# A change to a kernel

A Trainium2 kernel in raw Bass. Each change is traced through the code before it is run; then its result is given, and at the end why.

## The inputs

From the reference program:

~~~python
kernel_name = 'mk_gnn_ffn_d2_gnn_r8_99e1e2'
~~~

The reference program's inputs, by name, type and shape:

~~~text
x: float32 [1250, 512]
src: int32 [20000]
dst: int32 [20000]
L0_gnn_W: float32 [512, 1536]
L0_ffn_gate_w: float32 [512, 8]
L0_ffn_w1: float32 [8, 512, 256]
L0_ffn_w2: float32 [8, 256, 256]
L0_ffn_w3: float32 [8, 256, 512]
L0_ffn_n1: float32 [8, 256]
L0_ffn_n2: float32 [8, 256]
L1_gnn_W: float32 [512, 512]
L1_gnn_b: float32 [512]
L1_gnn_gamma: float32 [512]
L1_gnn_beta: float32 [512]
L1_ffn_w_gating: float32 [512, 6]
L1_ffn_gamma: float32 [512]
L1_ffn_w1: float32 [6, 512, 256]
L1_ffn_w2: float32 [6, 256, 512]
~~~

## The kernel

This version passes the check below. Parts that the changes do not touch are left out, as marked.

~~~python
import math
from contextlib import ExitStack
import concourse.bass as bass
from concourse import mybir
F32 = mybir.dt.float32
BF16 = mybir.dt.bfloat16
I32 = mybir.dt.int32
U32 = mybir.dt.uint32
U16 = mybir.dt.uint16
ALU = mybir.AluOpType
ACT = mybir.ActivationFunctionType
X_AXIS = mybir.AxisListType.X
N, E = 1250, 20000
P, T = 125, 10
D, C = 512, 4
HEADS, DH = 8, 64
EP, ET = 125, 160
HALF = N // 2
# ... lines 19 to 24 left out
WIDE, NOWHERE = 516, 1000000
SHARES = ((0, 112), (112, P))
PROJECTED_AT = ((6, 8), (8, 10), (10, 13), (13, 15), (15, 17), (17, 20), (20, 22), (22, 24), (24, 26), (26, 28))
QKV_PIECES = ((0, 4 * P), (4 * P, 8 * P), (8 * P, N))
# ... lines 29 to 36 left out
PARTS = 3
TM = 128
AHEAD = 3
# ... lines 40 to 43 left out
MT0 = (K0 * N + E0 * (TM - 1)) // TM
LEAST_TILES = -(-K0 * N // TM)
E1, H1 = 6, 256
MT1 = (N + E1 * (TM - 1)) // TM
# ... lines 48 to 53 left out
assert E == EP * ET and N == P * T and MT0 % LANES == 0
assert 2 * EP < 2 ** FIELD and 2 * THIRD < N <= 3 * THIRD and GEN_WIN * EP < 2 ** SHIFT and ET % GEN_WIN == 0
AGGREGATED = ((0, 4), (4, 8), (8, 10))
AT_ONCE = 2
TPIECES = ((0, 4), (4, 8), (8, 10))
KPIECES = ((0, 417), (417, 834), (834, N))
# ... lines 60 to 64 left out
ZEROED = E0 * CAP // TM + MT0 - K0 * N // TM
STATS_AT, ROWS_AT, LOGITS_AT, RANKS_AT = 5, 6, 7, 8
RING = []
for _u in range(UNITS):
    RING += [(_u, _b) for _b in range(BLOCKS)]
    if _u >= ROWS_AT and (_u - ROWS_AT) % PAIRS == 0:
        RING.append(("row", (_u - ROWS_AT) // PAIRS))
RING.append(("row", T - 1))
# ... lines 73 to 81 left out
def gnn_moe_kernel(nc, x, src, dst, L0_gnn_W, L0_ffn_gate_w, L0_ffn_w1, L0_ffn_w2, L0_ffn_w3,
                   L0_ffn_n1, L0_ffn_n2, L1_gnn_W, L1_gnn_b, L1_gnn_gamma, L1_gnn_beta,
                   L1_ffn_w_gating, L1_ffn_gamma, L1_ffn_w1, L1_ffn_w2, out):
    counts_d = nc.dram_tensor("counts_d", (N, N), F32).ap()
    planes_d = nc.dram_tensor("planes_d", (N, N), F32).ap()
    logs_d = nc.dram_tensor("logs_d", (N, N), F32).ap()
    slots0_d = nc.dram_tensor("slots0_d", (ZEROED * TM, WIDE), F32).ap()
    x_d = nc.dram_tensor("x_d", (N, WIDE), F32).ap()
    with ExitStack() as ctx:
# ... lines 91 to 94 left out
        X = sb("X", [P, T, D])
        XN = sb("XN", [P, T, D])
        XT = sb("XT", [128, C, N])
        R_W = sb("R_W", [128, 6144])
        R_B = sb("R_B", [128, 22500])
# ... lines 100 to 103 left out
        LNB = [R_B[0:P, 10000 + 1264 * b:10000 + 1264 * b + N] for b in range(2)]
        SC = [[R_A[0:P, 1250 * (2 * b + h):1250 * (2 * b + h) + N] for h in range(2)] for b in range(2)]
        PT = [R_W[0:P, 2 * N * b:2 * N * b + 2 * N].rearrange("p (j n) -> p j n", j=2 * T) for b in range(2)]
        OT = [R_W[:, 4 * N + P * b:4 * N + P * b + P] for b in range(2)]
        oh_src = R_B[0:EP, 10000:10000 + SLOTS * 210].bitcast(BF16).rearrange("p (g n) -> p g n", g=SLOTS)
        oh_half = R_B[0:EP, 10000:10000 + GROUP * 313].bitcast(BF16).rearrange("p (g n) -> p g n", g=GROUP)
        oh_dst = R_B[0:EP, 12500:12500 + SLOTS * P // 2].bitcast(BF16).rearrange("p (g n) -> p g n", g=SLOTS)
        iota_src = R_B[0:EP, 13000:13000 + 314].bitcast(U16)[:, 0:HALF]
        iota_dst = R_B[0:EP, 13320:13320 + 64].bitcast(U16)[:, 0:P]
        raw_idx = R_B[0:80, 13400:13900].bitcast(I32).rearrange("p (k e) -> p k e", k=2)
        idx_f = R_B[0:80, 13900:14400].rearrange("p (k e) -> p k e", k=2)
        span_diag = R_B[0:80, 15150:15470].rearrange("p (k q) -> p k q", k=4)
        span_tmp = R_B[0:T, 15500:15500 + 5 * ET].rearrange("p (k t) -> p k t", k=5)
        packed = R_A[0:P, 0:HALF].bitcast(I32)
        unpacked = R_A[0:P, 650:650 + N].bitcast(I32)
        CT = R_A[0:P, 1900:1900 + N]
        CT_b = R_A[0:P, 1900:1900 + N // 2].bitcast(BF16)
        ident_b = R_B[0:P, 17520:17584].bitcast(BF16)[:, 0:P]
        stage = [R_A[0:P, o:o + N].rearrange("p (i n) -> p i n", i=T) for o in (5650, 3150)]
        idxT = R_B[0:EP, 11700:11700 + 5 * ET].rearrange("p (k t) -> p k t", k=5)
        span_next = R_B[0:T, 16300:16300 + 4 * ET].rearrange("p (k t) -> p k t", k=4)
        win = R_B[0:EP, 14400:14400 + 3 * GEN_WIN].rearrange("p (k t) -> p k t", k=3)
        zero_rows = R_B[:, 17000:17000 + WIDE]
        ln_stage = [R_B[0:P, o:o + N].rearrange("p (i n) -> p i n", i=T) for o in (17600, 20200)]
        sumCT = R_B[0:P, 18900:18900 + N]
        W1E = R_B[:, 0:8192].rearrange("p (e n) -> p e n", e=E0)
        W2E = R_B[:, 8192:12288].rearrange("p (e n) -> p e n", e=E0)
        W3E = R_B[:, 14308:22500].rearrange("p (e n) -> p e n", e=E0)
        N1B = R_W[:, 0:2048]
        N2B = R_W[:, 2048:4096]
        WG = R_W[:, 4096:6144].rearrange("p (c n) -> p c n", c=C)
        def ring(off, width, n):
            return [R_A[:, off + width * k:off + width * k + width] for k in range(n)]
        rowsA, rowsAT, hid1, norm1, norm1T = (ring(0, 512, 3), ring(1536, 512, 2), ring(2560, 256, 2),
                                              ring(3072, 256, 3), ring(3840, 256, 2))
        hid2, norm2, norm2T, madeA = ring(4352, 256, 2), ring(4864, 256, 2), ring(5376, 256, 2), ring(5888, 512, 3)
        rows1, rows1T, act1, act1T = ring(0, WIDE, 3), ring(1548, 512, 2), ring(2572, 256, 2), ring(3084, 256, 2)
# ... lines 141 to 155 stand in the diff
        W2B = R_B[:, 12544:18688].rearrange("p (e n) -> p e n", e=E1)
        EARLY_GATHERS = 4
        rows = [R_B[0:P, WIDE * n:WIDE * n + WIDE] if n < K0 * EARLY_GATHERS else
                R_A[0:P, WIDE * (n - K0 * EARLY_GATHERS):WIDE * (n - K0 * EARLY_GATHERS) + WIDE] for n in range(K0 * T)]
        scaled = [R_W[0:P, WIDE * i:WIDE * i + WIDE] for i in range(7)] +\
                 [R_B[0:P, 20224 + WIDE * k:20224 + WIDE * k + WIDE] for k in range(3)]
        count_rows = [R_B[0:P, 14308 + N * k:14308 + N * k + N] for k in range(5)]
        plane_rows = [R_B[0:P, 20558:20558 + N], R_A[0:P, 5000:5000 + N]]
        ident = sb("ident", [128, 128])
        tiny = sb("tiny", [128, 1])
        zeros_b = sb("zeros_b", [1, 640], BF16)
        tile_off = sb("tile_off", [128, T])
        bounds = sb("bounds", [80, 4])
        spans = sb("spans", [T, 8])
        ctl_f = sb("ctl_f", [1, 32])
        ctl = sb("ctl", [1, 32], I32)
        deg_in = sb("deg_in", [P, T])
        deg_part = sb("deg_part", [P, T])
        deg_out = sb("deg_out", [P, T])
        has_edge = sb("has_edge", [P, T])
        inv_in = sb("inv_in", [P, T])
        out_max = sb("out_max", [P, T])
        neg_max = sb("neg_max", [P, 4])
        den = sb("den", [P, 4])
        rden = sb("rden", [P, 4])
        stats = sb("stats", [128, T, 6])
        mv = sb("mv", [128, T, 2])
        rstd = sb("rstd", [128, T])
        half_pow = sb("half_pow", [128, T])
        before = sb("before", [128, 128])
        ones = sb("ones", [128, 128])
        gate_w = sb("gate_w", [128, C, 8])
        logits = R_A[0:P, 6900:6980].rearrange("p (a b) -> p a b", a=10)
        top = R_A[0:P, 6980:7060].rearrange("p (a b) -> p a b", a=10)
        top_i = R_A[0:P, 7060:7140].bitcast(U32).rearrange("p (a b) -> p a b", a=10)
# ... lines 191 to 195 left out
        cnt_i = sb("cnt_i", [128, 8], I32)
        owner = R_B[0:1, 12288:12288 + 8 * MT0].rearrange("p (t e) -> p t e", e=8)
        owner_f = sb("owner_f", [1, MT0])
        owner_i = sb("owner_i", [1, MT0], I32)
        slot_f = sb("slot_f", [P, 2, T])
        slot = sb("slot", [P, 2, T], I32)
# ... lines 202 to 204 left out
        used_i = sb("used_i", [1, 1], I32)
        rms = sb("rms", [128, LANES])
        ps = ctx.enter_context(nc.psum_tensor("ps", [128, 8 * 512], F32))
        def bank(b, rows=128, cols=512, off=0):
            return ps[0:rows, 512 * b + off:512 * b + off + cols]
        def small_bank(b, n):
            return bank(b, P, 64 * n).bitcast(BF16).rearrange("p (i n) -> p i n", i=n)
        XR = [R_B[0:P, 13056:13056 + WIDE], R_W[0:P, 5250:5250 + WIDE], R_B[0:P, 13572:13572 + WIDE]]
# ... lines 213 to 226 left out
        token = sb("token", [128, MT1], I32)
        base_f = sb("base_f", [1, MT0])
        base_i = sb("base_i", [1, MT0], I32)
        names = """x_in edges_in w_in wq_in wg_in consts zero_made zeros_out idx_step idx_turned
# ... lines 231 to 235 left out
            picked log_taken rank_taken count_made rows_out0 rows_out1 rows_out2 slot_made gate_step
            gate_exp xs_in0 xs_in1 xs_in2 xs_turned xs_moved h1_made g1_made ss_made rms_made n1_made
            h1_turned h1_moved h2_made g2_made ss2_made rms2_made h2_scaled n2_made h2_turned h2_moved
            y_made y_moved y_stored counts_in0 counts_in1 counts_in2 logs_out0 logs_out1
            vec_in hs_made hs_first hs_left hs_second hs_third agg_made agt_moved hg_made hg_biased hg_stat hg_rstd hg_shift hg_gelu gate_sums
# ... lines 241 to 245 left out
        row_moved = [sem(f"row_moved{k}") for k in range(T)]
        def S(n):
            return s[n]
# ... lines 249 to 257 left out
        def scattered_by(i):
            return rows_out[i % 3] if i < EARLY_ROWS else row_moved[i]
        def gathered(i):
            return 16 * K0 * (1 if i < EARLY_ROWS else 2)
        @block.sync
        def _(sp):
# ... lines 264 to 270 left out
            def load_qkv(part, done):
                sp.dma_start(Wqkv[:, :, part * D:part * D + D],
                             L0_gnn_W[:, part * D:part * D + D].rearrange("(c p) n -> p c n", c=C)).then_inc(done, 16)
# ... lines 274 to 279 left out
            def move(dest, source, done):
                for a, z in SHARES:
                    sp.dma_start(dest[a:z], source[a:z]).then_inc(done, 16)
# ... lines 283 to 285 left out
            def zero_tiles(k):
                a, z = 9 * k, min(9 * k + 9, ZEROED)
                sp.dma_start(slots0_d[a * TM:z * TM, :].rearrange("(t p) d -> p t d", p=TM),
                             zero_rows.unsqueeze(1).to_broadcast([TM, z - a, WIDE])).then_inc(S("zeros_out"), 16)
            for b in range(T):
# ... lines 291 to 293 left out
                move(counts_d[:, b * P:b * P + P].rearrange("(i p) d -> p i d", p=P), stage[b % 2], counts_out[b % 2])
                sp.wait_ge(S("ln_masked"), b + 1)
                move(logs_d[:, b * P:b * P + P].rearrange("(i p) d -> p i d", p=P), ln_stage[b % 2], logs_out[b % 2])
            def load_logs(i):
                if i > 1:
                    sp.wait_ge(S("z_made"), 6 * PAIRS * (i - 1))
                move(LNB[i % 2], logs_d[i * P:i * P + P, :], logs_in[i % 2])
# ... lines 301 to 309 left out
            def load_counts_of(tiles):
                for i in tiles:
# ... lines 312 to 314 left out
                    move(count_rows[i % 5], counts_d[i * P:i * P + P, :], count_rows_in[i % 5])
            def store_planes(tiles):
                for i in tiles:
                    sp.wait_ge(S("planes_made"), i + 1)
                    above_zero(sp, S("planes_out"), 32 * i)
                    move(planes_d[i * P:i * P + P, :], plane_rows[i % 2], S("planes_out"))
# ... lines 321 to 351 left out
            base = {}
            def load_rows0(t):
                above_zero(sp, S("xs_turned"), t - 2)
                base[t] = sp.value_load(base_i[0:1, t:t + 1], min_val=0, max_val=(ZEROED - 1) * TM)
                sp.dma_start(rowsA[t % 3], slots0_d[bass.ds(base[t], TM), 0:D]).then_inc(xs_in[t % 3], 16)
# ... lines 357 to 367 left out
            load_w1e(6)
            sp.wait_ge(S("s_made"), 6 * (9 * PAIRS + 3))
            load_w1e(7)
            load_w2e(0)
            sp.wait_ge(S("slot_made"), 1)
            for k in range(3):
                sp.wait_ge(rows_out[k], 16 * K0 * len(range(k, EARLY_ROWS, 3)))
            sp.wait_ge(S("p_turned"), BLOCKS * (UNITS - 1))
            for t in range(3):
                load_rows0(t)
            sp.wait_ge(S("s_made"), 6 * UNITS)
            load_w1e(4)
            sp.wait_ge(S("z_made"), 6 * UNITS)
            for e in (1, 2, 3, 6, 7):
                load_w2e(e)
            sp.wait_ge(S("o_made"), UNITS - 1)
            load_norm(L0_ffn_n1, N1B, S("nrm_in"))
            sp.wait_ge(S("o_made"), UNITS)
            load_norm(L0_ffn_n2, N2B, S("gam_in"))
            def load_counts(i):
                if i == 0:
                    sp.wait_ge(S("log_made"), T)
                    sp.dma_start(gate_w[:, :, 0:E1], L1_ffn_w_gating.rearrange("(c p) n -> p c n", c=C))\
                      .then_inc(S("gate_in"), 16)
                move(counts_of[i], planes_d[i * P:i * P + P, :], S(f"counts_in{i // C}"))
            def store_rows0(t):
                sp.wait_ge(S("y_moved"), t + 1)
                above_zero(sp, S("y_stored"), 16 * t)
                sp.dma_start(slots0_d[bass.ds(base[t], TM), 0:D], madeA[t % 3]).then_inc(S("y_stored"), 16)
            for t in range(3, MT0 + 2):
                if t == EARLY_TILES:
                    sp.wait_ge(S("slot_made"), 3)
                    for i in range(EARLY_ROWS, T):
                        sp.wait_ge(row_moved[i], 16 * K0)
                if t < MT0:
# ... lines 403 to 408 stand in the diff
                if t > 5:
                    store_rows0(t - 6)
# ... lines 411 to 419 stand in the diff
            sp.wait_ge(S("rows_added"), K0 * T)
            for e in range(E1):
                sp.dma_start(W1B[:, e, :].rearrange("p (c n) -> p c n", c=C),
                             L1_ffn_w1[e].rearrange("(c p) n -> p c n", c=C)).then_inc(S("w1b_in"), 16)
            def keep_rows(i):
                sp.wait_ge(S("xn_made"), 2 * T + i + 1)
                move(x_d[P * i:P * i + P, 0:D], X[:, i, :], S("x_kept"))
            for i in range(KEPT_AHEAD):
                keep_rows(i)
            sp.wait_ge(S("agg_made"), C * len(AGGREGATED))
            for e in range(E1):
                sp.dma_start(W2B[:, e, :].rearrange("p (c n) -> p c n", c=2),
                             L1_ffn_w2[e].rearrange("(c p) n -> p c n", c=2)).then_inc(S("w2b_in"), 16)
            for i in range(KEPT_AHEAD, T):
                keep_rows(i)
            def load_rows1(t):
                above_zero(sp, S("z_turned"), t - 2)
                above_zero(sp, S("token_made"), t - 2)
                first = sp.value_load(base_i[0:1, t:t + 1], min_val=0, max_val=(ZEROED - 1) * TM)
                sp.dma_start(rows1[t % 3], slots0_d[bass.ds(first, TM), :]).then_inc(xs_in[t % 3], 16)
            sp.wait_ge(S("slot1_made"), 1)
            sp.wait_ge(S("rows1_out"), 16 * EARLY_UNIT_ROWS)
            for t in range(EARLY_UNITS):
                load_rows1(t)
            sp.wait_ge(S("gate1_made"), 1)
            move(x_d.rearrange("(i p) w -> p i w", p=P)[:, :, D:WIDE], gate_rows, S("x_kept"))
            sp.wait_ge(S("slot1_made"), 3)
            for i in range(EARLY_UNIT_ROWS, T):
                sp.wait_ge(row_moved[i], gathered(i) + 16)
            for t in range(EARLY_UNITS, 3):
                load_rows1(t)
            for t in range(3, MT1):
                load_rows1(t)
            for k in range(3):
                sp.wait_ge(rows_out[k], SCATTERED0[k] + 16 * len(range(k, MT1, 3)))
        @block.tensor
        def _(pe):
            pe.wait_ge(S("consts"), 1)
            pe.wait_ge(S("idx_step"), 2)
            for k in range(2):
                for r in range(2):
                    ins = pe.transpose(bank(6, EP, 80, (2 * k + r) * 80), idx_f[:, k, EP * r:EP * r + EP],
                                       ident[0:80, 0:80])
            ins.then_inc(S("idx_turned"), 1)
            pe.wait_ge(S("diag_made"), 4)
            pe.matmul(bank(4, T, 320), ones[0:80, 0:T], span_diag.rearrange("p k q -> p (k q)"),
                      start=True, stop=True).then_inc(S("span_sums"), 1)
            def count_tile(b, k, first, last):
                return pe.matmul(bank(b % 2, P, THIRD), oh_dst[:, k, :], oh_src[:, k, 0:THIRD], start=first,
                                 stop=last, skip_group_check=True)
            def count_halves(k, first, last):
                pe.matmul(bank(0, P, 512), oh_dst[:, k, :], oh_half[:, k, 0:512], start=first, stop=last,
                          skip_group_check=True)
                return pe.matmul(bank(1, P, HALF - 512), oh_dst[:, k, :], oh_half[:, k, 512:HALF],
# ... lines 474 to 495 left out
            def project(n):
# ... lines 497 to 511 left out
                if 2 <= n < 26:
                    m = n - 2
                    part, j, (a, z) = 1 - m // 12, m % 4, QKV_PIECES[m // 4 % 3]
                    w = part * D + j * 128
# ... lines 516 to 518 left out
                else:
                    i = n if n < 2 else n - 24
                    for c in range(C):
                        ins = pe.matmul(b[0:P, :], XT[:, c, i * P:i * P + P], Wqkv[:, c, 2 * D:3 * D],
# ... lines 523 to 556 left out
            all_hold = pe.value_load(ctl[0:1, T:T + 1], min_val=0, max_val=1)
            def attention_and_after(planes):
                pe.wait_ge(S("ct_moved"), 3 * T)
                pe.wait_ge(S("qkv_moved"), 32)
                def release_ring(n):
# ... lines 562 to 564 left out
                    if u == "row":
# ... lines 566 to 619 left out
                def turn_normed_row(i):
                    n = RING_AT[("row", i)]
# ... lines 622 to 676 left out
                def turn_tile(t):
# ... lines 678 to 681 left out
                    expert[t] = pe.value_load(owner_i[0:1, t:t + 1], min_val=0, max_val=E0 - 1)
# ... lines 683 to 706 left out
                def third_product(t):
# ... lines 708 to 711 left out
                    product(6 + t % 2, norm2T[t % 2], W3E, expert[t], 2, D).then_inc(S("y_made"), 1)
# ... lines 713 to 746 left out
                turn_second(2)
                third_product(1)
                turn_first(4)
                third_product(2)
                second_product(4)
                turn_tile(6)
                turn_tile(7)
                turn_first(5)
                turn_second(3)
                first_product(6)
                second_product(5)
                turn_second(4)
                third_product(3)
                third_product(4)
                for t in range(7, MT0 + 2):
                    if t <= MT0:
                        turn_first(t - 1)
                    if t < MT0:
                        first_product(t)
                    turn_second(t - 2)
                    if t + 1 < MT0:
                        turn_tile(t + 1)
                    if t <= MT0:
                        second_product(t - 1)
                    third_product(t - 2)
                pe.wait_ge(S("y_moved"), MT0)
                pe.wait_ge(S("gate_in"), 32)
                for c in range(C):
                    ins = pe.matmul(bank(2, 128, E1), ones[:, :], gate_w[:, c, 0:E1], start=c == 0, stop=c == C - 1)
                ins.then_inc(S("gate_sums"), 1)
                def keep_busy(n):
                    for _ in range(n):
                        pe.matmul(bank(0, 128, 128), ident[:, :], ones[:, :], start=True, stop=True)
                keep_busy(BUSY_AHEAD)
                pe.wait_ge(row_moved[0], gathered(0))
                keep_busy(BUSY_GATHERED)
# ... lines 783 to 795 stand in the diff
                            for c in range(C):
                                ins = aggregate(i, k, c, n, C * n + c)
                                if i == T - 1 and k == PARTS - 1:
                                    ins.then_inc(S("agg_made"), 1)
                def aggregate_rest(n, c):
                    g = C * n + c
                    pe.wait_ge(S("agt_moved"), g + 1 if g < 2 else C * AT_ONCE + g - 1)
                    for i in range(T):
                        for k in range(PARTS):
                            ins = aggregate(i, k, c, AT_ONCE + n, g % 2)
                    ins.then_inc(S("agg_made"), 1)
                def project_tile(j):
                    piece = [a <= j < z for a, z in AGGREGATED].index(True)
                    pe.wait_ge(S("agt_moved"), C * piece + C)
                    above_zero(pe, S("hg_biased"), j - 1)
                    for c in range(C):
                        ins = pe.matmul(bank(2 + j % 2, P), AGT[:, c, j * P:j * P + P], WG[:, c, :],
                                        start=c == 0, stop=c == C - 1)
                    ins.then_inc(S("hg_made"), 1)
                pe.wait_ge(S("wg_in"), 32)
                def turn_unit(i):
                    if i == 0:
                        pe.wait_ge(S("agt_moved"), C * AT_ONCE)
                    pe.wait_ge(S("xn_made"), 2 * T + i + 1)
                    above_zero(pe, S("xt_moved"), 2 * T + i - 1 if i > 1 else 2 * T)
                    for c in range(C):
                        ins = pe.transpose(bank(4 + i % 2, 128, P, c * P), X[:, i, c * 128:c * 128 + 128], ident[0:P, 0:P])
                    ins.then_inc(S("xt_turned"), 1)
                def copies(rows):
                    return rows.unsqueeze(1).to_broadcast([rows.shape[0], COPIES, rows.shape[1]])
                def copies_bank(b, rows, n):
                    return bank(b, rows, COPIES * n).rearrange("p (w n) -> p w n", w=COPIES)
                def route_unit(i):
                    if i == 0:
                        pe.wait_ge(S("gate_step"), 2)
# ... lines 831 to 836 left out
                def rank_base():
                    pe.wait_ge(S("agt_moved"), C * len(AGGREGATED))
# ... lines 839 to 845 left out
                def rank_unit(i):
                    if i and i != EARLY_UNIT_ROWS:
                        rank_rest(i - 1)
                    if i == EARLY_UNIT_ROWS:
                        pe.wait_ge(S("gate_step"), 3)
# ... lines 851 to 854 left out
                def turn_rows1(t):
# ... lines 856 to 861 left out
                    expert1[t] = pe.value_load(owner_i[0:1, t:t + 1], min_val=0, max_val=E1 - 1)
# ... lines 863 to 879 left out
                def output_product(t):
# ... lines 881 to 887 left out
                    product(6 + t % 2, act1T[t % 2], W2B, expert1[t], 2, D).then_inc(S("yy_made"), 1)
# ... lines 889 to 954 left out
            with pe.If(all_hold):
                pe.nop().then_inc(S("slots_free"), SLOTS)
                rest_ahead()
                for b in range(T):
                    pieces = list(range(*PROJECTED_AT[b]))
                    for part, (first, last) in enumerate(WINDOW_PARTS):
                        if part < len(pieces):
                            project(pieces[part])
                        window_part(b, first, last)
                        if b and part == 1:
# ... lines 965 to 990 left out
        def _(act):
# ... lines 992 to 1018 left out
            def move_projected(n):
                b = bank(5 + n % 3)
                act.wait_ge(S("qkv_made"), n + 1)
                if 2 <= n < 26:
                    m = n - 2
                    part, j, (a, z) = 1 - m // 12, m % 4, QKV_PIECES[m // 4 % 3]
                    if part:
# ... lines 1026 to 1047 left out
            all_hold = act.value_load(ctl[0:1, T:T + 1], min_val=0, max_val=1)
# ... lines 1049 to 1091 left out
            def move_normed_row(i):
                n = RING_AT[("row", i)]
# ... lines 1094 to 1171 left out
            for t in range(7, MT0 + 2):
# ... lines 1173 to 1181 left out
                if t == MT0:
                    act.wait_ge(S("gate_step"), 1)
                    act.activation(gates[:, 0, :], gates[:, 0, :], ACT.Exp).then_inc(S("gate_exp"), 1)
            def first_part(i):
                act.wait_ge(S("hs_made"), i + 1)
                act.activation(HP[i][0], HS[i % 3], ACT.Copy).then_inc(S("hs_first"), 1)
            def second_part(i):
                act.wait_ge(S("hs_left"), i + 1)
                act.activation(HP[i][1], HS[i % 3], ACT.Copy).then_inc(S("hs_second"), 1)
# ... lines 1191 to 1193 left out
            def move_aggregate(n, c):
                a, z = (P * i for i in AGGREGATED[n])
                act.wait_ge(S("agg_made"), C * n + c + 1)
# ... lines 1197 to 1201 left out
            def hidden_gelu(j):
                act.wait_ge(S("hg_shift"), j + 1)
                act.activation(HG[j % 4], HG[j % 4], ACT.Gelu).then_inc(S("hg_gelu"), 1)
            def weights_by_gamma():
                act.wait_ge(S("gam_in"), 32)
                act.wait_ge(S("w1b_in"), 16 * E1)
                for c in range(C):
                    part = W1B[:, :, H1 * c:H1 * c + H1]
                    act.activation(part, part, ACT.Copy, scale=GAM1[:, c:c + 1]).then_inc(S("xg_made"), 1)
            def unit_rows(i):
                act.wait_ge(S("ln_rstd"), 3 * T + i + 1)
                act.activation(scaled[i][:, 0:D], X[:, i, :], ACT.Identity, bias=shift[0:P, i:i + 1],
# ... lines 1214 to 1292 left out
        def _(pool):
            c = [0]
            def link(ins):
                c[0] += 1
                ins.then_inc(S("pool_chain"), 1)
                pool.wait_ge(S("pool_chain"), c[0])
            pool.memset(zero_rows[:, 0:D], 0.0)
            pool.iota(zero_rows[:, D:WIDE].bitcast(I32), [[0, WIDE - D]], base=NOWHERE, channel_multiplier=0)\
# ... lines 1301 to 1305 left out
            link(pool.iota(tile_off[:, :], [[P, T]], base=0, channel_multiplier=0,
                           allow_small_or_imprecise_dtypes=True))
            pool.iota(iota_src, [[1, HALF]], base=0, channel_multiplier=0)
            pool.iota(iota_dst, [[1, P]], base=0, channel_multiplier=0)
            pool.iota(iota8[:, :], [[1, 8]], base=0, channel_multiplier=0, allow_small_or_imprecise_dtypes=True)
            pool.iota(iotaT[:, :], [[1, MT0]], base=0, channel_multiplier=0, allow_small_or_imprecise_dtypes=True)
            pool.iota(span_tmp[:, 0, :], [[1, 2], [2, 80]], base=0, channel_multiplier=0,
                      allow_small_or_imprecise_dtypes=True)
            pool.iota(span_tmp[:, 1, :], [[1, 2], [2, 80]], base=int(BIG), channel_multiplier=0,
                      allow_small_or_imprecise_dtypes=True)
            pool.memset(span_next, 1.0)
            link(pool.iota(spans[:, 0:2], [[P, 2]], base=0, channel_multiplier=P,
                           allow_small_or_imprecise_dtypes=True))
            link(pool.affine_select(out=before[:, :], in_=ones[:, :], compare_op=ALU.is_gt, fill=0.0, base=0,
                                    pattern=[[1, 128]], channel_multiplier=-1))
            pool.affine_select(out=before[:, :], in_=before[:, :], compare_op=ALU.not_equal, fill=1.0, base=-125,
                               pattern=[[0, 128]], channel_multiplier=1)
            link(pool.iota(counted[:, 0, :], [[CAP, 8]], base=0, channel_multiplier=0,
                           allow_small_or_imprecise_dtypes=True))
            pool.affine_select(out=ident[:, :], in_=ident[:, :], compare_op=ALU.not_equal, fill=1.0, base=0,
                               pattern=[[-1, 128]], channel_multiplier=1).then_inc(S("consts"), 1)
# ... lines 1327 to 1357 left out
            for k in range(3):
                ins = pool.iota(XR[k][:, D:WIDE].bitcast(I32), [[0, WIDE - D]], base=NOWHERE, channel_multiplier=0)
# ... lines 1360 to 1365 left out
            def split_counts(i):
                pool.wait_ge(count_rows_in[i % 5], 32 * (i // 5) + 48)
                above_zero(pool, S("planes_out"), 32 * (i - 1))
                row = plane_rows[i % 2]
                high, low = (row.bitcast(BF16)[:, N * k:N * k + N] for k in range(2))
                link(pool.tensor_scalar(row, count_rows[i % 5], -127.5, ROUNDER, ALU.add, ALU.add))
                link(pool.tensor_scalar(high, row, ROUNDER, None, ALU.subtract))
# ... lines 1373 to 1375 left out
                if i < T // 2:
                    split_counts(2 * i)
                    split_counts(2 * i + 1)
                if i == T - 2:
                    inverse_degrees()
                masks_of(i)
                slot_words(i)
                slots_of(i)
                if i == 0:
                    pool.wait_ge(S("zeros_out"), 16 * T)
                if i < T - 2:
                    for k in range(K0):
                        scatter_row(i, k)
            def inverse_rms(k, squares, n, made):
                pool.wait_ge(squares, n)
                pool.tensor_tensor(rms[:, k:k + 1], ssum[:, k:k + 1], half_pow[:, 0:1], ALU.pow).then_inc(made, 1)
            scatter_row(T - 2, 0)
            scatter_row(T - 2, 1)
            rstd_tile(S("ln_stat"), 2 * T, T - 1, 1.0, S("ln_rstd"))
            inverse_rms(0, S("ss_made"), 1, S("rms_made"))
            inverse_rms(0, S("ss_made"), 2, S("rms_made"))
            masks_of(T - 1)
            slot_words(T - 1)
            slots_of(T - 1)
            inverse_rms(0, S("ss_made"), 3, S("rms_made"))
            inverse_rms(1, S("ss2_made"), 1, S("rms2_made"))
            scatter_row(T - 1, 0)
            scatter_row(T - 1, 1)
            inverse_rms(1, S("ss2_made"), 2, S("rms2_made"))
            inverse_rms(0, S("ss_made"), 4, S("rms_made"))
            inverse_rms(1, S("ss2_made"), 3, S("rms2_made"))
            inverse_rms(0, S("ss_made"), 5, S("rms_made"))
            inverse_rms(1, S("ss2_made"), 4, S("rms2_made"))
            inverse_rms(0, S("ss_made"), 6, S("rms_made"))
            inverse_rms(1, S("ss2_made"), 5, S("rms2_made"))
# ... lines 1411 to 1422 stand in the diff
                for k in range(K0):
                    pool.indirect_dma_start(rows[K0 * i + k], None, slots0_d,
                                            bass.IndirectOffsetOnAxis(ap=slot[:, k, i:i + 1], axis=0))\
                        .then_inc(row_moved[i], 16)
            def row_root(i):
                rstd_tile(S("ln_stat"), 2 * T + i + 1, i, out_max[:, i:i + 1], S("ln_rstd"))
            for i in range(AHEAD):
# ... lines 1430 to 1440 stand in the diff
                rstd_tile(S("hg_stat"), j + 1, j, 1.0, S("hg_rstd"))
            def unit_root(j):
                r = rstd[0:P, j:j + 1]
                pool.wait_ge(S("ln_stat"), 3 * T + j + 1)
                link(pool.tensor_scalar(r, mv[0:P, j, 1:2], 1.0 + LN_EPS, LN_EPS * LN_EPS, ALU.mult, ALU.add))
                link(pool.tensor_tensor(r, r, half_pow[0:P, 0:1], ALU.pow))
                pool.tensor_scalar(shift[0:P, j:j + 1], mv[0:P, j, 0:1], r, -1.0, ALU.mult, ALU.mult)\
                    .then_inc(S("ln_rstd"), 1)
# ... lines 1449 to 1457 stand in the diff
            link(pool.memset(ones_b, 1.0))
            for i in range(T):
                pool.wait_ge(row_moved[i], gathered(i))
            def scatter_unit(i):
                pool.wait_ge(S("slot1_ready"), i + 1)
                pool.wait_ge(S("xg_made"), C + i + 1)
                pool.indirect_dma_start(slots0_d, bass.IndirectOffsetOnAxis(ap=slot[:, 0, i:i + 1], axis=0),
                                        scaled[i], None)\
                    .then_inc(S("rows1_out") if i < EARLY_UNIT_ROWS else row_moved[i], 16)
            hidden_root(0)
            hidden_root(1)
            hidden_root(2)
            unit_root(0)
            hidden_root(3)
            hidden_root(4)
            hidden_root(5)
            hidden_root(6)
            unit_root(1)
            unit_root(2)
            hidden_root(7)
# ... lines 1478 to 1483 stand in the diff
            unit_root(6)
            unit_root(7)
            hidden_root(8)
            scatter_unit(3)
            scatter_unit(4)
            scatter_unit(5)
            hidden_root(9)
            scatter_unit(6)
            scatter_unit(7)
            unit_root(8)
            unit_root(9)
            logit_roots()
            scatter_unit(8)
            scatter_unit(9)
            def gather_kept(t):
                pool.wait_ge(S("token_made"), t + 1)
                above_zero(pool, S("yy_moved"), t - 2)
                pool.indirect_dma_start(kept1[t % 3], None, x_d,
                                        bass.IndirectOffsetOnAxis(ap=token[:, t:t + 1], axis=0),
                                        bounds_check=N - 1, oob_is_err=False).then_inc(row_moved[t % 3], 16)
            def scatter_made(t):
                pool.wait_ge(S("yy_moved"), t + 1)
                pool.indirect_dma_start(out, bass.IndirectOffsetOnAxis(ap=token[:, t:t + 1], axis=0),
                                        made1[t % 3], None, bounds_check=N - 1, oob_is_err=False)\
                    .then_inc(rows_out[t % 3], 16)
            pool.wait_ge(S("x_kept"), 32 * (T + 1))
            for t in range(MT1 + 2):
                if t < MT1:
                    gather_kept(t)
                if t >= 2:
                    scatter_made(t - 2)
        @block.vector
        def _(dve):
            c = [0]
            def link(ins):
                c[0] += 1
                ins.then_inc(S("dve_chain"), 1)
                dve.wait_ge(S("dve_chain"), c[0])
# ... lines 1522 to 1606 left out
            all_hold = dve.value_load(ctl[0:1, T:T + 1], min_val=0, max_val=1)
            def unpack(b, source_sem, source_n):
# ... lines 1609 to 1614 left out
                dve.tensor_scalar(unpacked[:, 2 * THIRD:N], packed[:, 0:N - 2 * THIRD], 2 * FIELD, None,
# ... lines 1616 to 1624 left out
            def make_window(b, start, tiles, made, n):
                off = tile_off[0:EP, bass.ds(b, 1)] if not isinstance(b, int) else tile_off[0:EP, b:b + 1]
                dve.tensor_scalar(win[:, 0, 0:tiles], idxT[:, 1, bass.ds(start, tiles)], off, None, ALU.subtract)
                dve.tensor_copy(win[:, 1:3, 0:tiles], idxT[:, 2:4, bass.ds(start, tiles)]).then_inc(made, 1)
# ... lines 1629 to 1634 left out
            def open_window(b):
                start = dve.value_load(ctl[0:1, b:b + 1], min_val=0, max_val=ET - WIN)
# ... lines 1637 to 1653 left out
            with dve.Else():
                NW = ET // GEN_WIN
                dve.tensor_scalar(idxT[:, 4, :], node, float(HALF), None, ALU.is_ge).then_inc(S("gen_fold"), 1)
                dve.wait_ge(S("gen_fold"), 1)
                dve.scalar_tensor_tensor(idxT[:, 2, :], idxT[:, 4, :], -float(HALF), node, ALU.mult, ALU.add)\
# ... lines 1659 to 1663 left out
                def general_block(b, k):
                    for w in range(NW):
# ... lines 1666 to 1668 left out
                        for w0 in range(0, GEN_WIN, GROUP):
                            for t in range(GROUP):
                                dve.wait_ge(S("gen_free"), b * ET + w * GEN_WIN + (w0 + t + 1))
                                hot_tile(t, w0 + t, oh_half, HALF).then_inc(S("gen_hot"), 1)
# ... lines 1673 to 1677 left out
                        gstep(dve.tensor_copy(packed, ps[0:P, 0:HALF]), 1)
                        gstep(dve.tensor_scalar(unpacked[:, 0:HALF], packed, 2 ** SHIFT - 1, None, ALU.bitwise_and), 2)
                        gstep(dve.tensor_scalar(unpacked[:, HALF:N], packed, SHIFT, None, ALU.logical_shift_right), 3)
# ... lines 1681 to 1737 left out
            def normed_row(i):
                dve.wait_ge(S("ln_rstd"), T + i + 1)
                above_zero(dve, rows_out[i % 3], 16 * K0 * (i // 3))
                dve.tensor_scalar(XR[i % 3][:, 0:D], X[:, i, :], mv[0:P, i, 0:1], rstd[0:P, i:i + 1],
# ... lines 1742 to 1764 left out
            def early_owners(tiles, own, made):
                of, first = owner_f[:, 0:tiles], base_f[:, 0:tiles]
                link(dve.tensor_tensor(own, iotaT[:, 0:tiles].unsqueeze(2).to_broadcast([1, tiles, 8]),
                                       cnt[0:1, 2:3, :].to_broadcast([1, tiles, 8]), ALU.is_ge))
                link(dve.tensor_reduce(of, own, X_AXIS, ALU.add))
                link(dve.tensor_copy(owner_i[:, 0:tiles], of))
                link(dve.tensor_tensor(own, own, cnt[0:1, 3:4, :].to_broadcast([1, tiles, 8]), ALU.mult))
                link(dve.tensor_reduce(first, own, X_AXIS, ALU.add))
                link(dve.tensor_tensor(first, first, iotaT[:, 0:tiles], ALU.add))
                dve.tensor_scalar(base_i[:, 0:tiles], first, float(TM), None, ALU.mult).then_inc(made, 1)
            def early_done(tiles):
                link(dve.tensor_scalar(ahead, ahead, float(tiles), None, ALU.min))
# ... lines 1777 to 1791 left out
            def rest_passed(first, tiles):
                rest, of = owner[:, 0:tiles - first, :], owner_f[:, first:tiles]
                link(dve.tensor_tensor(rest, iotaT[:, 0:tiles - first].unsqueeze(2).to_broadcast([1, tiles - first, 8]),
                                       cnt[0:1, 2:3, :].to_broadcast([1, tiles - first, 8]), ALU.is_ge))
                link(dve.tensor_reduce(of, rest, X_AXIS, ALU.add))
            def rest_owners(first, tiles, experts):
                of = owner_f[:, first:tiles]
                link(dve.tensor_scalar(of, of, float(experts - 1), None, ALU.min))
                link(dve.tensor_copy(owner_i[:, first:tiles], of))
            def rest_shifts(first, tiles):
                rest, base = owner[:, 0:tiles - first, :], base_f[:, first:tiles]
                link(dve.tensor_tensor(rest, rest, cnt[0:1, 3:4, :].to_broadcast([1, tiles - first, 8]), ALU.mult))
                link(dve.tensor_reduce(base, rest, X_AXIS, ALU.add))
            def rest_bases(first, tiles, made):
                base = base_f[:, first:tiles]
                link(dve.scalar_tensor_tensor(base, iotaT[:, 0:tiles - first], taken[:, 0:1], base, ALU.add, ALU.add))
                dve.tensor_scalar(base_i[:, first:tiles], base, float(TM), None, ALU.mult).then_inc(made, 1)
# ... lines 1809 to 1847 left out
            def first_squares(t):
                if t == EARLY_TILES:
                    dve.wait_ge(S("slot_made"), 3)
                hidden_of[t] = dve.value_load(owner_i[0:1, t:t + 1], min_val=0, max_val=E0 - 1) * H0
# ... lines 1852 to 1931 left out
            for t in range(7, MT0 + 3):
# ... lines 1933 to 1942 left out
                if t == 7:
                    link(dve.tensor_scalar(used_i[:, :], ahead[:, 7:8], 16.0, 16.0 * EARLY_TILES, ALU.mult, ALU.add))
                    dve.tensor_tensor(gates[:, 0, :], top0[:, :, 1], top0[:, :, 0], ALU.subtract)\
                       .then_inc(S("gate_step"), 1)
            dve.wait_ge(S("gate_sums"), 1)
            dve.scalar_tensor_tensor(gate_w[:, :, 0:E1], bank(2, 128, E1).unsqueeze(1).to_broadcast([128, C, E1]),
                                     -1.0 / D, gate_w[:, :, 0:E1], ALU.mult, ALU.add).then_inc(S("gate_step"), 1)
            def add_rows(i, n, gate, nth):
                dve.scalar_tensor_tensor(X[:, i, :], rows[n][:, 0:D], gate, X[:, i, :],
# ... lines 1952 to 1957 left out
            def left_of_first(i):
                dve.wait_ge(S("hs_first"), i + 1)
                dve.tensor_tensor(HS[i % 3], HS[i % 3], HP[i][0], ALU.subtract).then_inc(S("hs_left"), 1)
            def third_part(i):
                dve.wait_ge(S("hs_second"), i + 1)
                dve.tensor_tensor(HP[i][2], HS[i % 3], HP[i][1], ALU.subtract).then_inc(S("hs_third"), 1)
            for i in range(T):
                dve.wait_ge(row_moved[i], gathered(i))
# ... lines 1966 to 1985 left out
            def add_bias(j):
# ... lines 1987 to 1989 left out
                dve.scalar_tensor_tensor(HG[j % 4], bank(2 + j % 2, P), inv_in[:, j:j + 1], BIAS[0:P, :],
                                         ALU.mult, ALU.add).then_inc(S("hg_biased"), 1)
            def hidden_stats(j):
                dve.wait_ge(S("hg_biased"), j + 1)
                link(dve.bn_stats(stats[0:P, j, :], HG[j % 4]))
                dve.bn_aggr(mv[0:P, j, :], stats[0:P, j, :]).then_inc(S("hg_stat"), 1)
            def centre_rows(j):
                dve.wait_ge(S("hg_stat"), j + 1)
                made_by["centre", j] = mark(
                    dve.scalar_tensor_tensor(HG[j % 4], HG[j % 4], mv[0:P, j, 0:1], GAMMA[0:P, :],
                                             ALU.subtract, ALU.mult))
            def shift_rows(j):
                dve.wait_ge(S("dve_chain"), made_by["centre", j])
                dve.wait_ge(S("hg_rstd"), j + 1)
                dve.scalar_tensor_tensor(HG[j % 4], HG[j % 4], rstd[0:P, j:j + 1], BETA[0:P, :],
                                         ALU.mult, ALU.add).then_inc(S("hg_shift"), 1)
            def add_layer(j):
                dve.wait_ge(S("hg_gelu"), j + 1)
                dve.tensor_tensor(X[:, j, :], X[:, j, :], HG[j % 4], ALU.add).then_inc(S("xn_made"), 1)
# ... lines 2009 to 2035 left out
            def early_units():
                dve.wait_ge(S("count_made"), 3)
                dve.tensor_scalar(cnt_i[0:1, :], bank(1, 1, 8), 0.0, None, ALU.add).then_inc(S("gate_step"), 1)
                dve.wait_ge(S("gate_step"), 3)
# ... lines 2040 to 2045 left out
            def gate_parts():
# ... lines 2047 to 2054 left out
                dve.tensor_copy(gate_rows, gates[:, 0, :].unsqueeze(2).to_broadcast([P, T, WIDE - D]))\
# ... lines 2056 to 2179 left out
            def take_tokens(t):
                dve.wait_ge(xs_in[t % 3], 16 * G0 + 16 * (t // 3) + 16)
                dve.tensor_copy(token[:, t:t + 1], rows1[t % 3][:, D:D + 1].bitcast(I32)).then_inc(S("token_made"), 1)
            def add_kept(t):
                dve.wait_ge(S("yy_made"), t + 1)
                dve.wait_ge(row_moved[t % 3], 16 * K0 + 16 * (t // 3) + 16)
                if t > 2:
                    dve.wait_ge(rows_out[t % 3], SCATTERED0[t % 3] + 16 * (t // 3))
                dve.scalar_tensor_tensor(made1[t % 3], bank(6 + t % 2), kept1[t % 3][:, D:D + 1],
                                         kept1[t % 3][:, 0:D], ALU.mult, ALU.add).then_inc(S("yy_moved"), 1)
# ... lines 2190 to 2198 left out
_OUTS = [((N, D), "float32")]
# ... lines 2200 to 2216 left out
~~~

## The check

Each version is built for the chip and then run in the instruction-level simulator with its race detector on. The run must end, and the outputs must be finite and agree with the reference within bounds. A version can fail by a data race, a semaphore race, a deadlock, NaN or inf, wrong values, a read of memory that it has not written, or a refusal by the build. The simulator fills memory that was never written with NaN and refuses most reads of bytes that still belong to an earlier tile.

## Change 1, to the kernel above

~~~diff
--- before.py
+++ after.py
@@ -141,15 +141,18 @@
         kept1, made1 = ring(3596, WIDE, 3), ring(5144, 512, 3)
         CS_A = XT[0:P, :, :]
         CS_B = XN[:, :, :].rearrange("p i d -> p (i d)")[:, 0:C * N].rearrange("p (i n) -> p i n", i=C)
-        CS_C = R_B[0:P, 10000:10000 + (T - 2 * C) * N].rearrange("p (i n) -> p i n", i=T - 2 * C)
-        counts_of = [part[:, i, :] for part, n in ((CS_A, C), (CS_B, C), (CS_C, T - 2 * C)) for i in range(n)]
-        planes_of = [row.bitcast(BF16).rearrange("p (k n) -> p k n", k=2) for row in counts_of]
+        counts_of = [part[:, i, :] for part in (CS_A, CS_B) for i in range(C)]
+        both_planes = [row.bitcast(BF16) for row in counts_of[0:2 * C]]
+        LOW_C = R_B[0:P, 13056:13056 + N].rearrange("p (i n) -> p i n", i=T - 2 * C)
+        HIGH_C = R_B[0:P, 10000:10000 + N].rearrange("p (i n) -> p i n", i=T - 2 * C)
+        low_of = [both[:, N:2 * N] for both in both_planes] + [LOW_C[:, i, :].bitcast(BF16) for i in range(T - 2 * C)]
+        high_of = [both[:, 0:N] for both in both_planes] + [HIGH_C[:, i, :].bitcast(BF16) for i in range(T - 2 * C)]
         HS = [R_W[0:P, WIDE * k:WIDE * k + D] for k in range(3)]
-        HP = [[R_B[0:P, 12544 + 768 * i + 256 * k:12800 + 768 * i + 256 * k].bitcast(BF16) for k in range(PARTS)]
+        HP = [[R_B[0:P, 14308 + 768 * i + 256 * k:14564 + 768 * i + 256 * k].bitcast(BF16) for k in range(PARTS)]
               for i in range(T)]
         BIAS, GAMMA, BETA = (R_B[:, 6144 + 512 * k:6656 + 512 * k] for k in range(3))
         AGT = R_A[:, 0:C * N].rearrange("p (c n) -> p c n", c=C)
-        HG = [R_B[0:P, o:o + D] for o in (8944, 9456, 21772, 8192)]
+        HG = [R_B[0:P, o:o + D] for o in (8944, 9456, 21988, 8192)]
         XU = [R_A[:, 5000 + C * P * k:5000 + C * P * k + C * P].rearrange("p (c n) -> p c n", c=C) for k in range(3)]
         W1B = R_B[:, 0:6144].rearrange("p (e n) -> p e n", e=E1)
         GAM1 = R_B[:, 7680:7680 + C]
@@ -403,6 +406,9 @@
                     load_rows0(t)
                 if 7 <= t < 7 + 4 * C and t % 2:
                     load_counts((t - 7) // 2)
+                if t == 4 * C + 9:
+                    sp.wait_ge(S("gate_step"), 1)
+                    move(LOW_C, planes_d[2 * C * P:N, HALF:N].rearrange("(i p) d -> p i d", p=P), S("counts_in2"))
                 if t == 4 * C + 7:
                     sp.wait_ge(S("ot_turned"), UNITS)
                     sp.dma_start(WG, L1_gnn_W.rearrange("(c p) n -> p c n", c=C)).then_inc(S("wg_in"), 16)
@@ -411,9 +417,9 @@
             for t in range(MT0 - 4, MT0):
                 store_rows0(t)
             sp.wait_ge(S("y_made"), MT0)
-            sp.wait_ge(row_moved[4], gathered(4))
-            move(CS_C, planes_d[2 * C * P:N, :].rearrange("(i p) d -> p i d", p=P), S("counts_in2"))
             sp.wait_ge(row_moved[T - 1], gathered(T - 1))
+            sp.wait_ge(S("counts_in2"), 32)
+            move(HIGH_C, planes_d[2 * C * P:N, 0:HALF].rearrange("(i p) d -> p i d", p=P), S("counts_in2"))
             for v, dest in ((L1_gnn_b, BIAS), (L1_gnn_gamma, GAMMA), (L1_gnn_beta, BETA)):
                 sp.dma_start(dest, v.partition_broadcast(128)).then_inc(S("vec_in"), 16)
             sp.dma_start(GAM1, L1_ffn_gamma.rearrange("(c p) -> p c", c=C), allow_slow_non_contiguous=True).then_inc(S("gam_in"), 16)
@@ -783,13 +789,13 @@
                 def aggregate(i, k, c, n, b):
                     a, z = (P * i_ for i_ in AGGREGATED[n])
                     for plane in planes:
-                        ins = pe.matmul(bank(b, 128, z - a), HP[i][k][:, c * 128:c * 128 + 128], planes_of[i][:, 1 - plane, a:z],
+                        ins = pe.matmul(bank(b, 128, z - a), HP[i][k][:, c * 128:c * 128 + 128], (low_of, high_of)[plane][i][:, a:z],
                                         start=i == 0 and k == 0 and plane == 0,
                                         stop=i == T - 1 and k == PARTS - 1 and plane == planes[-1])
                     return ins
                 for i in range(T):
                     if i % C == 0:
-                        pe.wait_ge(S(f"counts_in{i // C}"), 32 * C if i < 2 * C else 32)
+                        pe.wait_ge(S(f"counts_in{i // C}"), 32 * C if i < 2 * C else 32 * len(planes))
                     for k, made in enumerate((S("hs_first"), S("hs_second"), S("hs_third"))):
                         pe.wait_ge(made, i + 1)
                         for n in range(AT_ONCE):
@@ -1411,12 +1417,13 @@
             inverse_rms(0, S("ss_made"), 7, S("rms_made"))
             inverse_rms(1, S("ss2_made"), 6, S("rms2_made"))
             for t in range(7, MT0 + 1):
+                if t == 12:
+                    pool.wait_ge(S("gate_step"), 1)
+                    stored = pool.value_load(used_i[0:1, 0:1], min_val=16 * LEAST_TILES, max_val=16 * MT0)
                 if t < MT0:
                     inverse_rms(0, S("ss_made"), t + 1, S("rms_made"))
                 inverse_rms(1, S("ss2_made"), t, S("rms2_made"))
             pool.wait_ge(S("h1_made"), MT0)
-            pool.wait_ge(S("gate_step"), 1)
-            stored = pool.value_load(used_i[0:1, 0:1], min_val=16 * LEAST_TILES, max_val=16 * MT0)
             pool.wait_ge(S("y_stored"), stored)
             pool.tensor_tensor(rms[:, 2:3], half_pow[:, 0:1], half_pow[:, 0:1], ALU.mult)
             def gather_rows(i):
@@ -1430,11 +1437,11 @@
                 gather_rows(i)
             row_root(0)
             for i in range(AHEAD, T):
-                row_root(i - AHEAD + 1)
                 if i == EARLY_GATHERS:
                     pool.wait_ge(S("y_made"), MT0)
                     pool.wait_ge(S("y_stored"), 16 * MT0)
                 gather_rows(i)
+                row_root(i - AHEAD + 1)
             for i in range(T - AHEAD + 1, T):
                 row_root(i)
             def hidden_root(j):
@@ -1449,9 +1456,11 @@
             def logit_roots():
                 link(pool.tensor_scalar(out_max[:, :], mv[0:P, :, 1], 1.0, LN_EPS, ALU.mult, ALU.add))
                 pool.tensor_tensor(out_max[:, :], out_max[:, :], half_pow[0:P, :], ALU.pow).then_inc(S("ln_rstd"), 1)
-            for i in range(T):
-                ins = pool.iota(scaled[i][:, D:WIDE].bitcast(I32), [[0, WIDE - D]], base=P * i, channel_multiplier=1)
-            link(ins)
+            def number_rows(tiles):
+                for i in tiles:
+                    ins = pool.iota(scaled[i][:, D:WIDE].bitcast(I32), [[0, WIDE - D]], base=P * i, channel_multiplier=1)
+                link(ins)
+            number_rows(range(0, 7))
             pool.tensor_copy(before_b, before[0:P, 0:P])
             pool.tensor_tensor(after_b, ones[0:P, 0:P], before[0:P, 0:P], ALU.subtract)
             pool.tensor_scalar(first_slot, iota8[0:1, :], float(CAP), None, ALU.mult)
@@ -1478,6 +1487,8 @@
             unit_root(3)
             unit_root(4)
             unit_root(5)
+            pool.wait_ge(S("agg_made"), C * len(AGGREGATED))
+            number_rows(range(7, T))
             scatter_unit(0)
             scatter_unit(1)
             scatter_unit(2)
~~~

### Trace

1. Hunks in order.
- Views: CS_C is replaced by LOW_C (R_B 13056:14306) and HIGH_C (R_B 10000:11250). HP moves from 12544 to 14308:21988, and HG[2] from 21772 to 21988:22500.
- SP loop: LOW_C is loaded at t == 25 (4C+9) behind `gate_step` 1.
- SP tail: the wait on `row_moved[4]` and the CS_C load go. A wait on `counts_in2` 32 and the HIGH_C load come after `row_moved[T-1]`.
- PE: `aggregate` picks `(low_of, high_of)[plane][i]`, and the last wait becomes `32 * len(planes)`.
- Pool: `used_i` is read at t == 12, and `gather_rows(i)` goes before `row_root(i - AHEAD + 1)`.
- Pool: row numbers for scaled[0..6] and scaled[7..9] are split, the second group after `agg_made` 12 and before scatter_unit(0).

2. Is the plane selection the same? `high, low = (row.bitcast(BF16)[:, N * k:N * k + N] ...)` puts high in bf16 0:1250 and low in 1250:2500. The old index `1 - plane` gave low for plane 0. Now low_of is `both[:, N:2 * N]` and high_of `both[:, 0:N]`. For rows 8 and 9, low is fp32 columns 625:1250, the loaded `HALF:N`, and high is `0:HALF`. LOW_C is [125, 2, 625], and its source, 250 rows seen as (i p), is [125, 2, 625]. Each slice bitcasts to 1250 bf16. The values match.

3. Does anything still ask for counts_of[8]? `load_counts((t - 7) // 2)` runs for odd t from 7 to 21, giving i = 0..7. The list has eight entries, on `counts_in0` and `counts_in1`.

4. Is 13056:14306 free at t = 25? XR[0] is 13056:13572 and XR[2] 13572:14088. Their scatters are complete. SP waited `rows_out[k]` for the early rows and, at EARLY_TILES, `row_moved[i]` 16*K0 for the rest, with `slot_made` 3. DVE wrote XR before the scatters, and the slots need the logits, which need PE's turn of every XR row. The owner array ends at 12288 + 8*27 = 12504, W2E at 12288, and W3E starts at 14308. The top two floats 14306:14308 stay unused. A view in 14088:14306 from the omitted lines cannot be checked; the `gate_step` wait orders the load after DVE's read of top0.

5. Is planes_d rows 8 and 9 stored by then? store_planes(9) waits `planes_out` 288, which covers row 8. Row 9 needs 320, and that wait would be in omitted lines. Plane row 9 is sourced from R_A 5000:6250, which norm2T (5376:5888) and madeA reuse for the tiles long before t = 25. Those overwrites in a passing kernel need that store finished, so the order is implied though the wait itself is not printed.

6. Can SP stall on `gate_step`? DVE raises it to 1 in its own iteration 7, behind no printed need for tile 25. Only DVE increments it, in order, so `>= 1` has one meaning.

7. `counts_in2`: two shares of 16 for LOW_C make 32. SP waits for 32 before HIGH_C, giving 64. With both planes PE waits 64, with one plane 32. The Trainium skill warns of two DMAs in flight sharing one semaphore; here the second group starts only after all 32, so 32 can only mean LOW_C. With one plane HIGH_C is never read and its completion never waited for. Does later code touch 10000:11250? Printed neighbours are HG[1] up to 9968, W2B from 12544 and W1B up to 6144. None does.

8. HIGH_C lies in W2E. SP has waited `y_made` 27, and PE issues all second products before that last third product; matmuls complete in program order. Closed.

9. Does HP overwrite live W3E? HP[i] is 14308+768i. Rows 0..3 cover 14308:17380, exactly experts 0, 1 and 2 (1024 each). Their gathers follow `y_stored` >= stored, so every used tile has passed its third product. Unused tail tiles take the clipped expert 7 at 21476:22500, disjoint. Row 4 onward is gathered after `y_made` 27, so HP[9] at 21220:21988, which does overlap expert 7, is safe. ACT's write follows `hs_made`, which follows that row's gather. The boundary fits exactly.

10. HP against LOW_C: 14306 < 14308. HP[9] ends at 21988, where HG[2] begins, and HG[2] ends at 22500, the tensor's end. Whether a small view (before_b, ones_b) sits in 22284:22500 stands in omitted lines; it cannot be decided.

11. HP against later owners. W2B (12544:18688) covers LOW_C and part of HP; SP loads it after `agg_made` 12, PE's last aggregate. scaled[7..9] is 20224:21772, now inside HP[7..9]. Their row numbers are written after `pool.wait_ge(S("agg_made"), C * len(AGGREGATED))`. ACT's unit_rows(7..9) waits `ln_rstd` 38..40, raised by unit_root(7..9), all later on Pool than that wait. `link` holds the iotas before the scatters. scaled[0..6] lies in R_W and keeps its early numbering; columns 512:516 miss HS.

12. Does the new Pool wait close a cycle? agg_made reaches 8 in the main loop and 12 in aggregate_rest(0, 0..3), which needs ACT's move_aggregate and `agt_moved` up to 10. PE may interleave project_tile up to 7 and early turn_unit. Those need hidden_root(0..7) and unit_root up to 5, all issued before the wait. Only tiles 8 and 9 need piece 2, and hidden_root(8) stands after the wait. If PE or ACT did unit 6 before the last piece there would be a cycle, but that order is in omitted lines. SP has a similar wait, which gates W2B.

13. The reordered gathers. Buffers rows[0..19] are distinct. At i = 3, rows[6..7] (R_B up to 4128) lie in W1E, guarded by `h1_made` 27. At i = 4 Pool waits `y_made` 27 and `y_stored` 432 with row_root(2) pending. PE's and SP's tile work needs no row_root, so no cycle. gather(9) follows row_root(6), which needs rows 0..6 added, all gathered; HS reuse turns only on ACT and DVE. SP's HIGH_C waits for gather 9, and PE needs it only at i = 8. Removing the `row_moved[4]` wait loses no ordering visible for either new buffer.

14. `used_i` at t == 12: DVE links its write, then raises `gate_step` in iteration 7. Pool has by then issued rms_made up to a count of 12 and rms2_made up to 11, past what DVE's iteration 7 can plausibly need. Bounds 320..432 are unchanged.

15. Weighing: no printed line gives a fault. The riskiest new access is HP over W3E and scaled[7..9]. It is closed by `pool.wait_ge(S("y_stored"), stored)`, by the `y_made` wait at row 4, and by the `agg_made` wait before number_rows. What remains is a hidden view in 14088:14306 or 22284:22500, or a hidden PE/ACT order that makes the agg_made wait a cycle. The forecast is a pass.

Verdict before the run: it passes the check (chance of passing: 77 in 100).

### Result

The version failed with a semaphore race.

~~~text
SemaphoreRace: The program ends on core 0 but no engine of the core is ordered after these semaphore increments. Wait for each on core 0 before the program ends (a plain Pool drain also waits for Pool's own DMAs):
  semaphore $196 counts_in2: SP (I-793) (incremented it to 64)
~~~

## Trying a fix

Step 7 found this: with one plane, HIGH_C's completion is never awaited. The message's I-793 is SP's second half of that move, taking counts_in2 to 64, while the waits stop at 32. A wait for 64 inside aggregate_rest also puts agg_made 12 behind HIGH_C.

~~~diff
--- before.py
+++ after.py
@@ -807,4 +807,5 @@
                     g = C * n + c
                     pe.wait_ge(S("agt_moved"), g + 1 if g < 2 else C * AT_ONCE + g - 1)
+                    pe.wait_ge(S("counts_in2"), 64)
                     for i in range(T):
                         for k in range(PARTS):
~~~

Both plane paths now wait for all four increments of 16, while the one-plane main loop still needs only LOW_C. PE reaches aggregate_rest after row 9's hs parts, hence after the gather that SP awaits before HIGH_C, so no cycle appears. Later users of 10000:11250 behind agg_made 12 follow the DMA too. A second fault in left-out views or waits remains possible, but the message names only this increment. Chance of passing: 86 in 100.

The patched version passed the check.

The pass confirms that a wait for 64 in `aggregate_rest` cures the race in the checked run; the patched version was not run on a chip. The calls of `aggregate_rest` stand in left-out lines; that PE makes them after the main loop is taken from the waits on `agt_moved` and on `agg_made` 12. Nothing printed shows a run of the two-plane path. The patch adds more order than needed: on the one-plane path PE holds its last column group for HIGH_C, which it never reads. By the message's rule, a wait for 64 on SP after its last `rows_out` waits would do without holding PE; that was not run.

## Why change 1 failed

The deciding rule comes from the message: some engine must be ordered after every DMA's semaphore increment before the program ends, even one whose data nobody reads. Before the change, the single CS_C load was met by PE's wait for 32 on either path. That the checked run took the one-plane path is inferred from the counts.

On a chip harm looks unlikely: no printed line touches R_B 10000:11250 after the aggregation. The later W1B loads, awaited through `w1b_in`, span 128 partitions and so all 16 engines, and the Trainium skill's DMA page says a semaphore write lands after every earlier write of its engine. Not run.

The trace in hindsight. Step 7 stated the fault and then asked only whether later code touches 10000:11250. It assumed that a DMA with no reader and no reuse needs no wait, which treats completion as a memory question only. The kernel's habit of ending SP with waits such as `sp.wait_ge(rows_out[k], SCATTERED0[k] + 16 * len(range(k, MT1, 3)))` shows final increments being collected, though those belong to the stores to `out`, whose data matters. Step 15 then dropped the point, saying that no printed line gives a fault.

The recounted ranges in steps 9 and 10 hold.

To carry over. When a load is split and its second half is needed on one branch only, compare the final count of its semaphore with the largest wait on each branch. On every path that issues a DMA, some engine has to be ordered after its completion increments before the program ends, by a wait or, for Pool's own DMAs, by a plain Pool drain, even where nothing reads its data.
